# A change to a kernel

A Trainium2 kernel in Tile. Each change is traced through the code before it is run; then its result is given, and at the end why.

## The inputs

The reference program's inputs, by name, type and shape:

~~~text
x: float32 [6250, 512]
src: int32 [100000]
dst: int32 [100000]
node_vec1: float32 [6250, 1]
L0_gnn_W1: float32 [512, 8]
L0_gnn_b1: float32 [8]
L0_gnn_gamma: float32 [8]
L0_gnn_beta: float32 [8]
L0_gnn_W2: float32 [8, 512]
L0_gnn_b2: float32 [512]
L0_ffn_w_gate: float32 [1408, 512]
L0_ffn_w_up: float32 [1408, 512]
L0_ffn_w_down: float32 [512, 1408]
L1_gnn_alpha: float32 []
L1_gnn_W: float32 [512, 512]
L1_gnn_b: float32 [512]
L1_ffn_switch_w: float32 [16, 512]
L1_ffn_switch_b: float32 [16]
L1_ffn_expert_w: float32 [16, 512, 512]
L1_ffn_expert_b: float32 [16, 512]
~~~

## The kernel

This version passes the check below. Parts that the changes do not touch are left out, as marked.

~~~python
from contextlib import ExitStack
from itertools import chain, islice
import concourse.bass as bass
import concourse.tile as tile
from concourse import mybir
from concourse.masks import make_identity
from concourse._compat import with_exitstack
F32 = mybir.dt.float32
BF16 = mybir.dt.bfloat16
F16 = mybir.dt.float16
F32R = mybir.dt.float32r
U8 = mybir.dt.uint8
# ... lines 13 to 16 left out
PSUM = bass.MemoryType.PSUM
DRAM = bass.MemoryType.DRAM
P = 128
N = 6250
D = 512
DC = D // P
NT = -(-N // P)
NP = NT * P
NTAIL = N - (NT - 1) * P
E = 100000
ET = -(-E // P)
ETAIL = E - (ET - 1) * P
H = 8
F = 1408
FC = F // P
NX = 16
CAP = int(1.2 * N / NX)
SLOTS = 512
EPS = 1e-5
GROUP = 8
SB = SLOTS // P
GE = 16
NG = NT + 1
NE = NG * GE
TW = 2 * H
TSCALE = 2.0 ** 8
XSCALE = 2.0 ** 11
X0SCALE = 2.0 ** 8
WSCALE = 2.0 ** 14
HSCALE = 2.0 ** -3
BIG = 1.5 * 2.0 ** 23
NL = 13
# ... lines 49 to 57 stand in the diff
XG = 9
MO = 2
XN = 2
OB = 2
CW = 1
BLOCKS = 28
# ... lines 64 to 70 left out
LATE_T = 47
FIRST_AT = 1
PER_SLOT = 6
FIRST_R = (0, 2)
LAST_R = (0, 1)
# ... lines 76 to 84 stand in the diff
    return NTAIL if t == NT - 1 else P
def edges(t):
    return ETAIL if t == ET - 1 else P
def group(i):
    return (i + 8) // GE
def tiles_of(g):
    return list(range(max(0, GE * g - 8), min(GE * g + 8, ET)))
def base(i):
    return min(max(8 * i - 64, 0), N + P - 1 - (N - 1) % P - P)
# ... lines 94 to 106 left out
):
    nc = tc.nc
    vec, act, pe, pool, sp = nc.vector, nc.scalar, nc.tensor, nc.gpsimd, nc.sync
    const = ctx.enter_context(tc.tile_pool(name="const", bufs=1))
    dram = ctx.enter_context(tc.tile_pool(name="dram", bufs=1, space=DRAM))
    t1 = dram.tile([NQ, TW], F16, name="t1")
# ... lines 113 to 119 left out
    ident = const.tile([P, P], F32, name="ident")
# ... lines 121 to 128 left out
    dw = const.tile([P, NE], F16, name="dw")
    vec.memset(dw, -1.0)
    iota_w = const.tile([P, P, 4], F16, name="iota_w")
    vec.tensor_copy(iota_w, iota_f[:, :P].rearrange("p (w o) -> p w o", o=1).to_broadcast([P, P, 4]))
    dinv = const.tile([P, NT], F32, name="dinv")
    cinv = const.tile([P, NT], F32, name="cinv")
# ... lines 135 to 140 left out
    def rsqrt(pl, o, v):
        n, k = v.shape
        i = pl.tile([P, k], I32, name=f"rs_i{k}")[:n]
        vec.tensor_scalar(i, v.bitcast(I32), 1, None, op0=ALU.logical_shift_right)
        y0 = pl.tile([P, k], F32, name=f"rs_y{k}", bufs=2)[:n]
        vec.tensor_scalar(y0.bitcast(I32), i, -1, 0x5F3759DF, op0=ALU.mult, op1=ALU.add)
        for it in range(3):
            a = pl.tile([P, k], F32, name=f"rs_a{k}")[:n]
            vec.scalar_tensor_tensor(a, y0, -0.5, y0, op0=ALU.mult, op1=ALU.mult)
            vec.tensor_tensor(a, a, v, op=ALU.mult)
            y1 = o if it == 2 else pl.tile([P, k], F32, name=f"rs_y{k}", bufs=2)[:n]
            vec.scalar_tensor_tensor(y1, a, 1.5, y0, op0=ALU.add, op1=ALU.mult)
            y0 = y1
    def ln_stats(pl, srcs, power=None):
        k = len(srcs)
        ag = pl.tile([P, k, 2], F32, name=f"ln_ag{k}")
        for j, s in enumerate(srcs):
            st = pl.tile([P, 6], F32, name="ln_st", bufs=4)
            vec.bn_stats(st, s)
            vec.bn_aggr(ag[:, j, :], st)
        mv = pl.tile([P, 3, k], F32, name=f"ln_mv{k}")
# ... lines 162 to 170 left out
    def transpose4(ps, s, name="tp", bufs=1):
        tp = ps.tile([P, DC, P], F32, name=name, bufs=bufs)
        for c in range(DC):
            pe.transpose(tp[:, c, :], s[:, c * P:(c + 1) * P], ident)
        return tp
    def col(v, shape):
        return v.rearrange("p (t o) -> p t o", o=1).to_broadcast(shape)
    def split3(pl, o, v, shape, name):
        for s in range(3):
            vec.tensor_copy(o[:, :, s, :], v)
            if s < 2:
                vec.tensor_tensor(v, v, o[:, :, s, :], op=ALU.subtract)
    def split2(o, v, scale):
        vec.tensor_scalar(o[:, :, 0, :], v, scale, None, op0=ALU.mult)
        vec.scalar_tensor_tensor(o[:, :, 1, :], v, scale, o[:, :, 0, :], op0=ALU.mult, op1=ALU.subtract)
    def one_hots(pl, g, bufs):
        o = pl.tile([P, 4, P, 4], F16, name="oh", bufs=bufs)
        vec.tensor_tensor(o, iota_w.rearrange("p (o w) k -> p o w k", o=1).to_broadcast([P, 4, P, 4]),
                          dw[:, g * GE:(g + 1) * GE].rearrange("p (a o k) -> p a o k", o=1, k=4).to_broadcast([P, 4, P, 4]),
                          op=ALU.is_equal)
        return o
    pidx = const.tile([P, QC], F32, name="pidx")
# ... lines 193 to 201 stand in the diff
            for i in tiles_of(g):
                if which(i):
                    if batches and batches[-1][-1] == i - 1 and len(batches[-1]) < nb:
                        batches[-1].append(i)
                    else:
                        batches.append([i])
            res = []
            for bt in batches:
                k, i0 = len(bt), bt[0]
                w = k * P
                hr = scratch(0)[:, :nb * P].bitcast(F16).rearrange("p (c e) -> p c e", c=2)
# ... lines 213 to 219 stand in the diff
                    d = scratch(1)[:, :nb * P].bitcast(F16).rearrange("p (c e) -> p c e", c=2)
                    for c in range(na, QC):
                        act.activation(d[:, c - na, :w], hr[:, 0, :w], AF.Abs, bias=npidx[:, c:c + 1])
                    act.activation(oq[:, na:, :w], d[:, :QC - na, :w], AF.Relu, scale=-1.0, bias=1.0)
                pg = bank().rearrange("p (k w) -> p k w", w=P)
                for q in range(k):
                    for c in range(QC):
# ... lines 227 to 232 left out
        def take_products(res, msgs):
# ... lines 234 to 238 left out
            for bt, pg in res:
                k, c = len(bt), bt[0] + 8
                for l in (8, 4, 2, 1):
# ... lines 242 to 246 left out
                    vec.copy_predicated(o, col(lo_bit[:, l.bit_length() - 1, c:c + k], [P, k, w]), pg[:, :k, l * H:l * H + w])
                q += k
            m2 = wk.tile([P, most, 2, H], F16, name="m2", bufs=3)[:, :n]
            split2(m2, m32, 1.0)
            q = 0
            for bt, _ in res:
# ... lines 253 to 259 stand in the diff
        for j, i in enumerate(tiles_of(g)):
            if not which(i):
                continue
            n = edges(i)
            pool.indirect_dma_start(
                out=msg[:n, j, :], out_offset=None, in_=table[:, :],
# ... lines 266 to 280 left out
    wp = wpool.enter_context(tc.tile_pool(name="wp", bufs=1))
    wq = [wp.tile([P, c, n], F16, name=f"w{m}h") for m, (c, n) in enumerate(((DC, F), (DC, F), (FC, D)))]
    wdl = wp.tile([P, FC, D], F16, name="w2l")
    wm = wp.tile([P, 3], F32, name="wm")
    rwm = wp.tile([P, 3], F32, name="rwm")
    sT = wp.tile([P, 2, DC, FC], F32, name="sT")
# ... lines 287 to 291 left out
    lo_bit = wp.tile([P, 4, NE], U8, name="lo_bit")
# ... lines 293 to 302 left out
    w1_s = gp.tile([P, DC, H], F32, name="w1_s")
    sp.dma_start(w1_s, w1.rearrange("(c p) h -> p c h", p=P))
    for i, r in enumerate((b1, gamma, beta)):
# ... lines 306 to 311 stand in the diff
        if full:
            eng.dma_start(xt[:, :full, :], x[blk[0] * P:(blk[0] + full) * P, :].rearrange("(k p) d -> p k d", p=P))
        if last:
            vec.memset(xt[:, full, :], 0.0)
            eng.dma_start(xt[:NTAIL, full, :], x[(NT - 1) * P:, :])
        return xt
    A, B = 8, ET + 8
    with tc.tile_pool(name="a_ps", bufs=2, space=PSUM) as ps, \
            tc.tile_pool(name="a_x", bufs=4) as xp, \
            tc.tile_pool(name="a_wk", bufs=3) as wk:
# ... lines 322 to 327 left out
        w13 = wk.tile([P, DC, 3 * H + 1], BF16, name="w13", bufs=1)
        split3(wk, w13[:, :, :3 * H].rearrange("p c (s h) -> p c s h", s=3), w1_s, None, "w1")
        vec.memset(w13[:, :, 3 * H:], 1.0)
        ones_b = wk.tile([P, P], BF16, name="ones_b", bufs=1)
        vec.memset(ones_b, 1.0)
        csum = wk.tile([P, 1, H], F32, name="csum", bufs=1)
# ... lines 334 to 340 stand in the diff
            pool.iota(t, pattern=[[per, NG], [0, GE]], base=-per, channel_multiplier=0)
            return t.rearrange("p g j -> p (g j)")[:, A:B]
        ti = wk.tile([P, NE], I32, name="ti", bufs=1)
# ... lines 344 to 351 stand in the diff
        vec.tensor_tensor(d16[:, 1, A:B], tj[:, A:B], pattern("pat_8", 8), op=ALU.subtract)
        pc = ps.tile([16, 8 * (NG + 2)], F32, name="pc", bufs=1)
        zero_psum(pc)
        def count(g):
# ... lines 356 to 358 left out
            eng = COUNT_ENGINES[g % len(COUNT_ENGINES)]
            getattr(nc, eng).tensor_tensor(o[:, :, :, :k], iota_c.rearrange("p w (m k) -> p w m k", m=2)[:, :, :, :k],
                              d16[:, :, a:a + k].rearrange("p (o m) k -> p o m k", o=1).to_broadcast([P, 16, 2, k]),
                              op=ALU.is_equal)
            for j, i in enumerate(ts):
                n = edges(i)
                pe.matmul(pc[:, 8 * g:8 * g + 16], o[:n, :, 0, j], o[:n, :, 1, j], start=False, stop=True,
                          skip_group_check=True)
        degs = []
# ... lines 368 to 374 stand in the diff
            dt = wk.tile([q, 4, 16], F32, name="dt", bufs=1)
            vec.tensor_copy(dt, pd[:q, :, :16])
            pool.dma_start(deg_d.rearrange("(c h) l -> h c l", c=4), dt)
            dr = wk.tile([NT, P], F32, name="dr", bufs=1)
            pool.dma_start(dr, deg_d.rearrange("(t h) l -> t (h l)", t=NT))
            degs.append(dr)
        def roots():
            dr, = degs
            vr = wk.tile([NT, 4, P], F32, name="vr", bufs=1)
            vec.tensor_scalar(vr[:, 0, :], dr, 1.0, None, op0=ALU.add)
# ... lines 385 to 400 stand in the diff
            r = wk.tile([P, NT], F32, name="r0")[:, :k]
            vec.tensor_tensor(r, rs0[:, a:e], dinv[:, a:e], op=ALU.mult)
            hv = hs1[:, a:e, :]
            m = wk.tile([P, NT, H], F32, name="m0")[:, :k, :]
            vec.tensor_tensor(m, col(nm[:, a:e], sh), csum.to_broadcast(sh), op=ALU.mult)
            vec.scalar_tensor_tensor(hv, hv, 1.0 / X0SCALE, m, op0=ALU.mult, op1=ALU.add)
            vec.tensor_tensor(hv, hv, col(r, sh), op=ALU.mult)
            hp = hp1[:, a:e]
            split2(hp, hv, TSCALE)
            sp.dma_start(t1[a * P:e * P, :].rearrange("(k p) w -> p k w", p=P),
                          hp.rearrange("p k s h -> p k (s h)"))
        spl = getattr(nc, SPLIT_ENGINE)
        def quotient(o, v):
            spl.tensor_scalar(o, v, -float(NL // 2), 1.0 / NL, op0=ALU.add, op1=ALU.mult)
            spl.tensor_scalar(o, o, BIG, None, op0=ALU.add)
            spl.tensor_scalar(o, o, -BIG, None, op0=ALU.add)
        def split_src():
            sr = wk.tile([71, 11 * P], I32, name="sr", bufs=1)
            pool.dma_start(sr, src_r.rearrange("(q r) -> q r", q=71))
            hq = wk.tile([71, 11 * P], F32, name="hq", bufs=1)
            spl.tensor_copy(hq, sr)
            quotient(hq, hq)
            hh_ = wk.tile([71, 11 * P], F16, name="hh_", bufs=1)
            spl.tensor_copy(hh_, hq)
            pool.dma_start(hi_d[0].rearrange("(q r) e -> q (r e)", q=71), hh_)
            hh2 = wk.tile([71, 11 * P], F16, name="hh2", bufs=1)
            spl.tensor_scalar(hh2, hh_, -float(P), None, op0=ALU.add)
            pool.dma_start(hi_d[1].rearrange("(q r) e -> q (r e)", q=71), hh2)
            hf = wk.tile([P, NE], F32, name="hf", bufs=1)
            lo_f = wk.tile([P, NE], F32, name="lo_f", bufs=1)
            spl.tensor_copy(lo_f[:, A:B], src_i[:, A:B])
            quotient(hf[:, A:B], lo_f[:, A:B])
# ... lines 433 to 468 stand in the diff
                        pe.matmul(ph[:, j, :], xq[:, c, :], w13[:, c], start=(c == 0 and q == 0),
                                  stop=(c == DC - 1 and q == 1))
            vec.tensor_scalar(nm[:, bs_], ph[:, :k, 3 * H], -1.0 / (X0SCALE * D), None, op0=ALU.mult)
            vec.tensor_reduce(hs1[:, bs_, :], ph[:, :k, :3 * H].rearrange("p k (s h) -> p k h s", s=3), AX.X, ALU.add)
# ... lines 473 to 483 stand in the diff
        ones = cw.tile([P, P], F32, name="ones")
        vec.memset(ones, 1.0)
        def spread_max(o, v):
            pm = ps.tile([P, 512], F32, name="q_pm", bufs=1)
            pe.transpose(pm[:1, :P], v, ident)
# ... lines 489 to 514 left out
        def quantize():
# ... lines 516 to 535 left out
            vec.tensor_tensor(s2[:, 1], sc, s2[:, 0], op=ALU.subtract)
            yield
            for b in range(DC):
                for s, o in enumerate((wq[2], wdl)):
                    qs = wk.tile([P, FC, P], F16, name="q_qs", bufs=2)
# ... lines 541 to 552 stand in the diff
            mu = wk.tile([P, NB], F32, name="mu")[:, :k]
            rs = wk.tile([P, NB], F32, name="rs")[:, :k]
            sh = [P, k, H]
            vec.tensor_tensor(hb, s[:, :k, :], col(dinv[:, a:e], sh), op=ALU.mult)
            vec.tensor_tensor(hb, hb, rowc[:, 0:1, :].to_broadcast(sh), op=ALU.add)
            vec.tensor_reduce(mu, hb, AX.X, ALU.add)
            vec.tensor_scalar(mu, mu, 1.0 / H, None, op0=ALU.mult)
            vec.tensor_tensor(hb, hb, col(mu, sh), op=ALU.subtract)
# ... lines 561 to 567 stand in the diff
            vec.tensor_scalar(hb, hb, 0.0, None, op0=ALU.max)
            vec.tensor_tensor(hb, hb, col(dinv[:, a:e], sh), op=ALU.mult)
            hp = hp2[:, a:e]
            split2(hp, hb, TSCALE)
            sp.dma_start(t2[a * P:e * P, :].rearrange("(k p) w -> p k w", p=P),
# ... lines 573 to 584 stand in the diff
            msgs = gather_group(wk, g, t1, lambda i: not by_product(i))
            take_products(ready, msgs)
            ready = ahead
            acc = open_group(ps, g, hp1)
            for i in tiles_of(g):
                scatter(i, msgs[i], oh, acc)
            st = wk.tile([TW, 2 * P], F32, name="st", bufs=3)
            act.copy(st, acc)
            if g >= QUANT_FROM:
# ... lines 594 to 605 stand in the diff
    gnn.close()
    sizes = SIZES
    BL, t = [], 0
    for k in sizes:
        BL.append(list(range(t, t + k)))
# ... lines 611 to 613 left out
    fw = ffn.enter_context(tc.tile_pool(name="f_w", bufs=1))
    early = {i for g, js in enumerate(EARLY) for i in tiles_of(g) if (i + 8) % GE in js}
    KZ = 2 * 32 + TW + 1
# ... lines 617 to 621 left out
    def ask(g):
        while asked[0] <= min(g, NG - 1):
            msgs.update(gather_group(fw, asked[0], t2, lambda i: i not in early))
            asked[0] += 1
    carry = [None]
# ... lines 627 to 637 stand in the diff
            for g in range(first, blk[-1] + 2):
                ask(g)
                box = {}
                def start(g=g, box=box):
                    if g < len(EARLY):
                        take_products(ready.pop(g), msgs)
                    box["oh"] = one_hots(wk, g, 2)
                    box["acc"] = open_group(ps, g, hp2)
                def end(g=g, box=box):
                    acc = box["acc"]
                    if g:
                        j = g - 1 - blk[0]
                        s32 = wk.tile([TW, P], F32, name="s32")
                        vec.tensor_tensor(s32, acc[:, :P], carry[0], op=ALU.add)
                        vec.tensor_copy(aT[:TW, j, :], s32)
                        vec.tensor_copy(aT[32:32 + TW, j, :], s32)
                        vec.tensor_tensor(aT[64:64 + TW, j, :], s32, aT[:TW, j, :], op=ALU.subtract)
                    if g < NG - 1:
                        carry[0] = fw.tile([TW, P], F32, name="carry", bufs=2)
# ... lines 657 to 690 stand in the diff
            z = wk.tile([P, D], F32, name="z")
            act.activation(z, pz, AF.Relu, scale=dz[:, t:t + 1])
            vec.scalar_tensor_tensor(xt[:, j, :], z, sf[:, t:t + 1], xt[:, j, :], op0=ALU.mult, op1=ALU.add,
                                     accum_out=sx[:, j:j + 1])
        def norms(xt, js, sx):
            k = len(js)
            mv = wk.tile([P, 3, k], F32, name=f"mv{k}")
            nm = wk.tile([P, 2, k], F32, name=f"nm{k}")
            vec.tensor_scalar(nm[:, 0, :], sx, -1.0 / D, None, op0=ALU.mult)
            for q, j in enumerate(js):
                sq = wk.tile([P, D], F32, name="xn")
                act.activation(sq, xt[:, j, :], AF.Square, bias=nm[:, 0, q:q + 1], accum_out=nm[:, 1, q:q + 1])
            vec.tensor_scalar(mv[:, 0, :], nm[:, 1, :], 1.0 / D, EPS, op0=ALU.mult, op1=ALU.add)
            rsqrt(wk, mv[:, 1, :], mv[:, 0, :])
            vec.tensor_tensor(mv[:, 2, :], nm[:, 0, :], mv[:, 1, :], op=ALU.mult)
            return mv
        def two_parts(xt, mv, j, q):
            xn = wk.tile([P, D], F32, name="xn")
            ln_apply(xn, xt[:, j, :], mv, q)
            row = wk.tile([P, 2, D], F16, name="row")
            act.activation(row[:, 0, :], xn, AF.Copy, scale=XSCALE)
            vec.scalar_tensor_tensor(row[:, 1, :], xn, XSCALE, row[:, 0, :], op0=ALU.mult, op1=ALU.subtract)
            return row.rearrange("p s d -> p (s d)")
        def preparation(bi, first):
            blk = BL[bi]
            aT = aTs[bi % 2]
# ... lines 717 to 731 stand in the diff
            return box, steps, one, two
        dh, dl = wq[2], wdl
        def unit(f, k, box, hh, hl):
            w = k * P
            fs = slice(f * P, (f + 1) * P)
            p = [ps.tile([P, 4 * P], F32, name="big", bufs=6)[:, :w] for _ in range(2)]
# ... lines 738 to 757 left out
        def finish(blk, xt, js, sx):
# ... lines 759 to 761 left out
            for q, j in enumerate(js):
                t = blk[j]
                sp.dma_start(tab_d[t * P:(t + 1) * P, :], two_parts(xt, mvo, j, q))
                xs = wk.tile([P, D], F32, name="xs")
                act.activation(xs, xt[:, j, :], AF.Identity, scale=rs1[:, q:q + 1], bias=mvo[:, 2, q:q + 1])
                sp.dma_start(xs_d[t * P:(t + 1) * P, :], xs)
        def downward(blk, xt, hh, hl):
            k = len(blk)
            for j in range(k):
                po = ps.tile([P, D], F32, name="big", bufs=6)
                for f in range(FC):
                    for s, (a, b) in enumerate(((hh, dh), (hh, dl), (hl, dh))):
                        pe.matmul(po, a[:, f, j * P:(j + 1) * P], b[:, f, :], start=(f == 0 and s == 0),
                                  stop=(f == FC - 1 and s == 2))
                    if f < FC - 1:
                        yield
                js = [j - j % 2] if j == k - 1 and not j % 2 else [j - j % 2, j - j % 2 + 1]
                if j % 2 == 0:
                    so = wk.tile([P, len(js)], F32, name=f"so{len(js)}")
                vec.scalar_tensor_tensor(xt[:, j, :], po, fd, xt[:, j, :], op0=ALU.mult, op1=ALU.add,
                                         accum_out=so[:, j % 2:j % 2 + 1])
# ... lines 783 to 795 stand in the diff
            more = bi + 1 < len(BL)
            if more:
                box2, steps, one, two = preparation(bi + 1, blk[-1] + 2)
                ask(blk[-1] + 9)
            else:
                steps, one, two = [], [], []
            hh = wk.tile([P, FC, 4 * P], F16, name="hh")
            hl = wk.tile([P, FC, 4 * P], F16, name="hl")
            work = iter(steps)
            c0, c1, f1, f2 = next(v for b, v in PLAN if bi >= b)
            n = -(-len(steps) // ((c1 - c0) * 2 * DC))
            kd = len(BL[bi - 1]) if bi else 0
            done = [0, 0]
            def between():
                done[0] += 1
                while done[1] * (2 * DC * FC - 6) < done[0] * kd * FC:
                    done[1] += 1
                    next(down, None)
                if done[0] > c0 * 2 * DC:
                    for s in islice(work, n):
                        s()
            for f in range(FC):
# ... lines 818 to 824 stand in the diff
                old = new
                if f >= f1:
                    for s in one[(f - f1) * 2:(f - f1 + 1) * 2]:
                        s()
# ... lines 829 to 844 stand in the diff
    inv = ctx.enter_context(tc.tile_pool(name="inv", bufs=1))
    V = NX * SB
# ... lines 847 to 852 left out
    sent = []
    def experts(lst, blocks, top, room, piece, banks):
# ... lines 855 to 864 left out
        def turn(s):
            if s in blocks:
                tp, py = banks(s)
# ... lines 868 to 877 left out
        for _ in range(TURNED):
            yield
        for s in blocks:
# ... lines 881 to 895 left out
            st = pool.indirect_dma_start(
# ... lines 897 to 901 left out
    with tc.tile_pool(name="e_ps", bufs=1, space=PSUM) as ps, \
            tc.tile_pool(name="e_w", bufs=1) as ew, \
            tc.tile_pool(name="e_wk", bufs=1) as wk:
        def half(src):
            for c in range(0, DC, CW):
                st = wk.tile([P, CW, D], F32, name="st")
# ... lines 908 to 913 left out
        def whole(name, shape, pattern, base=0, per=0):
# ... lines 915 to 944 left out
        before = ew.tile([P, P], F32, name="before")
# ... lines 946 to 948 left out
        vec.tensor_scalar(fill, fill, float(CAP), None, op0=ALU.min)
        mhalf = ew.tile([P, 1], F32, name="mhalf")
        vec.memset(mhalf, -0.5)
        z = ew.tile([P, 8], F32, name="z")
        done = z[:, 7:8]
# ... lines 954 to 966 left out
        vec.tensor_scalar(ab, ab, al, None, op0=ALU.mult)
# ... lines 968 to 978 left out
        def make_list(lst, n, full):
            ig, isc, ips, ev = lst
            count, nb, u, over, place = (z[:, q:q + 1] for q in range(5))
# ... lines 982 to 990 left out
            pl = ps.tile([P, 9, NX], F32, name="pr")
# ... lines 992 to 1020 left out
        def tile_(t, ag):
            aT = wk.tile([P, DC, P], F32, name="aT")
# ... lines 1023 to 1039 left out
            xn = wk.tile([P, D], F32, name="xn3", bufs=XN)
            vec.scalar_tensor_tensor(x3, pw, sc[:, t:t + 1], x3, op0=ALU.mult, op1=ALU.add)
            mv = ln_stats(wk, [x3], mhalf if t >= LATE_T else None)
# ... lines 1043 to 1047 left out
            tp = ps.tile([P, 2 * DC, P], F16, name="tph")
            for c in range(2 * DC):
                pe.transpose(tp[:, c, :], xhl[:, c * P:(c + 1) * P], ident_h)
            xT = wk.tile([P, 2 * DC, P], F16, name="xT")
# ... lines 1052 to 1069 left out
            oh = oh3[:, :NX]
# ... lines 1071 to 1127 left out
                r = wk.tile([P, 4, P, 4], F16, name="oh", bufs=OB).rearrange("p a b c -> p (a b c)").bitcast(F32)
# ... lines 1129 to 1131 left out
        def banks(k):
            if k == 2:
                return ps.tile([P, 2 * DC, P], F16, name="tph"), ps.tile([P, D], F32, name="pw")
# ... lines 1135 to 1146 left out
        with tc.manual_schedule(engines=MANUAL):
            for g in range(NG):
# ... lines 1149 to 1151 left out
                oh = one_hots(wk, g, OB)
# ... lines 1153 to 1189 left out
    with tc.If(more > BLOCKS):
        with tc.tile_pool(name="j_ps", bufs=2, space=PSUM) as ps, \
                tc.tile_pool(name="j_wk", bufs=2) as wk:
            for _ in experts(last_list, range(BLOCKS, V), NT * P, lambda s: (wk.tile([P, 2 * D], F32, name="r", bufs=8),),
# ... lines 1194 to 1197 left out
def whole_kernel(ctx, tc, x, src_m, src_t, dst_m, dst_t, sf_m, sf_t, src_r, wg_n, wu_n, wd_n, *rest):
    nc = tc.nc
    vec, sp = nc.vector, nc.sync
    top = ctx.enter_context(tc.tile_pool(name="top", bufs=1))
    src_i = top.tile([P, NE], I32, name="src_i")
    dst_i = top.tile([P, NE], I32, name="dst_i")
# ... lines 1204 to 1210 left out
def kernel(**inputs):
# ... lines 1212 to 1236 left out
    for name, a in given.items():
        a = np.ascontiguousarray(a)
        arrays[f"in_{name}_dram"] = a
        args.append(nc.dram_tensor(f"in_{name}_dram", a.shape, mybir.dt.from_np(a.dtype),
                                   kind="ExternalInput").ap())
    args.append(nc.dram_tensor("out_0_dram", (N, D), F32, kind="ExternalOutput").ap())
# ... lines 1243 to 1246 left out
~~~

## The check

Each version is built for the chip and then run in the instruction-level simulator with its race detector on. The run must end, and the outputs must be finite and agree with the reference within bounds. A version can fail by a data race, a semaphore race, a deadlock, NaN or inf, wrong values, a read of memory that it has not written, or a refusal by the build. The simulator fills memory that was never written with NaN and refuses most reads of bytes that still belong to an earlier tile. Tile gives a tile its slot at its first write; tiles of one tag take their slots in the order in which the code first writes them, while other ready work may be reordered; a deadlock over slots is found when the kernel is built. The race detector takes semaphore waits and drains, with what follows from them, as order. Queue order serves between TensorE's matmuls and transposes, except in the row-tile case below; on another engine it does not order a compute instruction's write after an earlier compute instruction's read, whatever the distance. It also counts as data races, when nothing orders them, two engines on one PSUM bank and 32-partition quadrant, reads included; two matmuls from different row tiles of one tiling mode into one bank and quadrant; and two Pool instructions in which different Q7 cores both read or both write the same 16 partitions, the cores being counted from each operand's start partition. A wait on an engine's compute instruction covers its earlier compute instructions. Most reads of SBUF or PSUM bytes last written under another tensor's name are refused, padding included.

## Change 1, to the kernel above

~~~diff
--- before.py
+++ after.py
@@ -1,4 +1,4 @@
-from contextlib import ExitStack
+from contextlib import ExitStack, nullcontext
 from itertools import chain, islice
 import concourse.bass as bass
 import concourse.tile as tile
@@ -49,9 +49,17 @@
 QC = 4
 NQ = P * QC * NL
 HALF = (4, 5, 6, 7, 12, 13, 14, 15)
-PRODUCT = (HALF + (0, 1),)
+PRODUCT = (HALF + (0, 1),) * 9 + (HALF,)
 EARLY = [HALF] * 6
 ON_ACT = (2, 3)
+ON_ACT_LATE = (2, 2)
+LATE_G = 28
+ENDS = (9, 18, 27, 36, 45, 49)
+WZ_AT = 3
+ON_ACT2 = 2
+OH_LATE = 0
+OH_PIECES = 1
+SPARE = 8
 NBATCH = 4
 ESCALE = 2.0 ** 10
 WEVERY = 3
@@ -76,9 +84,9 @@
 LAST_P = (0, 0, 2)
 QUANT_FROM = 0
 COUNT_ENGINES = ('vector',)
-SPLIT_ENGINE = 'vector'
+SPLIT_ENGINE = 'gpsimd'
 MANUAL = {mybir.EngineType.PE}
-SIZES = [3, 3] + [4] * 10 + [3]
+SIZES = [3, 2] + [4] * 11
 BY_ACT = ((0,), (0,), (0,))
 PLAN = ((0, (0, 3, 3, 5)),)
 def rows(t):
@@ -183,19 +191,21 @@
     def split2(o, v, scale):
         vec.tensor_scalar(o[:, :, 0, :], v, scale, None, op0=ALU.mult)
         vec.scalar_tensor_tensor(o[:, :, 1, :], v, scale, o[:, :, 0, :], op0=ALU.mult, op1=ALU.subtract)
-    def one_hots(pl, g, bufs):
+    def one_hots(pl, g, bufs, pieces=1):
         o = pl.tile([P, 4, P, 4], F16, name="oh", bufs=bufs)
-        vec.tensor_tensor(o, iota_w.rearrange("p (o w) k -> p o w k", o=1).to_broadcast([P, 4, P, 4]),
-                          dw[:, g * GE:(g + 1) * GE].rearrange("p (a o k) -> p a o k", o=1, k=4).to_broadcast([P, 4, P, 4]),
-                          op=ALU.is_equal)
+        n = 4 // pieces
+        for a in range(0, 4, n):
+            vec.tensor_tensor(o[:, a:a + n], iota_w.rearrange("p (o w) k -> p o w k", o=1).to_broadcast([P, n, P, 4]),
+                              dw[:, g * GE + 4 * a:g * GE + 4 * (a + n)].rearrange("p (a o k) -> p a o k", o=1, k=4)
+                              .to_broadcast([P, n, P, 4]), op=ALU.is_equal)
         return o
     pidx = const.tile([P, QC], F32, name="pidx")
     pool.iota(pidx, pattern=[[P, QC]], base=0, channel_multiplier=1, allow_small_or_imprecise_dtypes=True)
     npidx = const.tile([P, QC], F32, name="npidx")
     vec.tensor_scalar(npidx, pidx, -1.0, None, op0=ALU.mult)
-    def products(wk, bank, table, which, nb, most, tab, scratch):
+    def products(wk, bank, table, which, nb, most, tab, scratch, on_act):
         tab = tab.rearrange("p (c l s h) -> p c l s h", c=QC, l=NL, s=2)
-        sp.dma_start(tab.rearrange("p c l s h -> p c (l s h)"),
+        loaded = sp.dma_start(tab.rearrange("p c l s h -> p c (l s h)"),
                      table.rearrange("(c p l) w -> p c (l w)", p=P, l=NL))
         def ask_products(g):
             batches = []
@@ -213,7 +223,7 @@
                 sp.dma_start(hr[:, :, :w], hi_d[:, i0:i0 + k, :].rearrange("(o c) k e -> o c (k e)", o=1).to_broadcast([P, 2, w]))
                 oq = wk.tile([P, QC, nb * P], F16, name="oq")
                 vec.tensor_scalar(oq[:, :2, :w], hr[:, :, :w], pidx[:, 0:1], None, op0=ALU.is_equal)
-                na = ON_ACT[k > 2]
+                na = on_act(g)[k > 2]
                 for c in range(2, na):
                     vec.tensor_scalar(oq[:, c, :w], hr[:, 0, :w], pidx[:, c:c + 1], None, op0=ALU.is_equal)
                 if na < QC:
@@ -253,7 +263,7 @@
                 for i in bt:
                     msgs[i] = m2[:, q].rearrange("p s h -> p (s h)")
                     q += 1
-        return ask_products, take_products
+        return ask_products, take_products, loaded.ins
     def gather_group(pl, g, table, which=lambda i: True):
         msg = pl.tile([P, GE, TW], F16, name="msg", bufs=6)
         res = {}
@@ -306,6 +316,11 @@
         act.dma_start(rowc[:, i, :], r.to_broadcast([P, H]))
     XB = [list(range(b, min(b + 4, NT))) for b in range(0, NT, 4)]
     def load_x(pl, blk, name, eng, bufs=None):
+        if blk == [NT - 1] and name == "xt":
+            xt = pl.tile([P, 1, D], F32, name="xt_last", bufs=1)
+            vec.memset(xt, 0.0)
+            eng.dma_start(xt[:NTAIL, 0, :], x[(NT - 1) * P:, :])
+            return xt
         xt = pl.tile([P, 4, D], F32, name=name, bufs=bufs)
         k, last = len(blk), blk[-1] == NT - 1
         full = k - last
@@ -334,7 +349,7 @@
         nm = wk.tile([P, NT], F32, name="nm", bufs=1)
         sv = wk.tile([P, NT], F32, name="sv", bufs=1)
         rs0 = wk.tile([P, NT], F32, name="rs0", bufs=1)
-        mhalf = wk.tile([P, 4], F32, name="mhalf", bufs=1)
+        mhalf = wk.tile([P, NT], F32, name="mhalf", bufs=1)
         vec.memset(mhalf, -0.5)
         def pattern(name, per):
             t = wk.tile([P, NG, GE], I32, name=name, bufs=1)
@@ -344,8 +359,7 @@
         tj = wk.tile([P, NE], I32, name="tj", bufs=1)
         bs = wk.tile([P, NE], I32, name="bs", bufs=1)
         pool.iota(bs, pattern=[[8, NE]], base=-P, channel_multiplier=0)
-        vec.tensor_scalar(bs, bs, 0, base(ET - 1), op0=ALU.max, op1=ALU.min)
-        vec.tensor_tensor(dw[:, A:B], dst_i[:, A:B], bs[:, A:B], op=ALU.subtract)
+        pool.tensor_scalar(bs, bs, 0, base(ET - 1), op0=ALU.max, op1=ALU.min)
         vec.tensor_scalar(ti[:, A:B], dst_i[:, A:B], 15, None, op0=ALU.bitwise_and)
         vec.tensor_copy(d16[:, 0, A:B], ti[:, A:B])
         vec.tensor_scalar(tj[:, A:B], dst_i[:, A:B], 4, None, op0=ALU.logical_shift_right)
@@ -368,7 +382,7 @@
         def degrees():
             dg = wk.tile([16, NP // 16], F32, name="dg", bufs=1)
             vec.tensor_copy(dg, pc[:, 8:8 + NP // 16])
-            pd = ps.tile([P, DC, P], F32, name="tp", bufs=3)
+            pd = ps.tile([P, DC, P], F32, name="tp", bufs=5)
             q = NP // 64
             for c in range(4):
                 pe.transpose(pd[:q, c, :16], dg[:, c * q:(c + 1) * q], ident[:16, :16])
@@ -385,16 +399,19 @@
             rsqrt(wk, vr[:, 1, :], vr[:, 0, :])
             vec.tensor_scalar(vr[:, 2, :], dr, 1.0, None, op0=ALU.max)
             vec.reciprocal(vr[:, 3, :], vr[:, 2, :])
-            pd2 = ps.tile([P, DC, P], F32, name="tp", bufs=3)
-            pe.transpose(pd2[:, 0, :NT], vr[:, 1, :], ident[:NT, :NT])
-            pe.transpose(pd2[:, 1, :NT], vr[:, 3, :], ident[:NT, :NT])
-            vec.tensor_copy(dinv, pd2[:, 0, :NT])
-            vec.tensor_copy(cinv, pd2[:, 1, :NT])
             vec.scalar_tensor_tensor(vr[:, 2, :], vr[:, 0, :], TSCALE, vr[:, 1, :], op0=ALU.mult, op1=ALU.mult)
             rd = wk.tile([NT, 2, P], F32R, name="rd", bufs=1)
             vec.tensor_copy(rd[:, 0, :], vr[:, 2, :])
             vec.tensor_tensor(rd[:, 1, :], vr[:, 2, :], rd[:, 0, :], op=ALU.subtract)
             pool.dma_start(rd_d.rearrange("s (t p) -> t s p", p=P), rd.bitcast(F32))
+            degs.append(vr)
+        def turn_roots():
+            vr = degs[1]
+            pd2 = ps.tile([P, DC, P], F32, name="tp", bufs=5)
+            pe.transpose(pd2[:, 0, :NT], vr[:, 1, :], ident[:NT, :NT])
+            pe.transpose(pd2[:, 1, :NT], vr[:, 3, :], ident[:NT, :NT])
+            vec.tensor_copy(dinv, pd2[:, 0, :NT])
+            vec.tensor_copy(cinv, pd2[:, 1, :NT])
         def send(a, e):
             k = e - a
             sh = [P, k, H]
@@ -433,36 +450,43 @@
             spl.scalar_tensor_tensor(lo_f[:, A:B], hf[:, A:B], -float(NL), lo_f[:, A:B], op0=ALU.mult, op1=ALU.add)
             lo_i = wk.tile([P, NE], U8, name="lo_i", bufs=1)
             spl.tensor_copy(lo_i[:, A:B], lo_f[:, A:B])
+            return lo_i
+        def bits(lo_i):
             for b in range(4):
-                spl.tensor_scalar(lo_bit[:, b, A:B], lo_i[:, A:B], b, 1, op0=ALU.logical_shift_right, op1=ALU.bitwise_and)
+                vec.tensor_scalar(lo_bit[:, b, A:B], lo_i[:, A:B], b, 1, op0=ALU.logical_shift_right, op1=ALU.bitwise_and)
         todo = iter(range(NG))
+        powed = sent = 0
         for b, blk in enumerate(XB):
             if b + 4 < len(XB):
                 xts[b + 4] = load_x(xp, XB[b + 4], "xt", sp)
             if b == 3:
-                split_src()
+                pool.tensor_tensor(bs[:, A:B], dst_i[:, A:B], bs[:, A:B], op=ALU.subtract)
+                pool.tensor_copy(dw[:, A:B], bs[:, A:B])
+                lo_i = split_src()
             if b == 8:
                 load_weights(0)
                 pw1 = ps.tile([P, 4, 3 * H + 1], F32, name="ph")
                 for c in range(DC):
                     pe.matmul(pw1[:, 0, :], ones_b, w13[:, c, :], start=(c == 0), stop=(c == DC - 1))
                 vec.tensor_reduce(csum[:, 0, :], pw1[:, 0, :3 * H].rearrange("p (s h) -> p h s", s=3), AX.X, ALU.add)
-            for _ in range(7):
+            for _ in range(8):
                 g = next(todo, None)
                 if g is not None:
                     count(g)
-            if b == 8:
+            if b == 7:
                 degrees()
+            if b == 9:
+                roots()
             if b == 10:
-                roots()
+                turn_roots()
             k, xt = len(blk), xts.pop(b)
             bs_ = slice(blk[0], blk[0] + k)
             ph = ps.tile([P, 4, 3 * H + 1], F32, name="ph")
             for j, t in enumerate(blk):
-                tp = transpose4(ps, xt[:, j, :], bufs=3)
-                xh = wk.tile([P, DC, P], F16, name="xh")
+                tp = transpose4(ps, xt[:, j, :], bufs=5)
+                xh = wk.tile([P, DC, P], F16, name="xh", bufs=5)
                 act.activation(xh, tp, AF.Copy, scale=X0SCALE)
-                xl = wk.tile([P, DC, P], F16, name="xl")
+                xl = wk.tile([P, DC, P], F16, name="xl", bufs=5)
                 vec.scalar_tensor_tensor(xl, tp, X0SCALE, xh, op0=ALU.mult, op1=ALU.subtract)
                 for c in range(DC):
                     for q, xq in enumerate((xh, xl)):
@@ -473,11 +497,17 @@
             for j, t in enumerate(blk):
                 sq = wk.tile([P, D], F32, name="sq")
                 act.activation(sq, xt[:, j, :], AF.Square, bias=nm[:, t:t + 1], accum_out=sv[:, t:t + 1])
-            vec.tensor_scalar(sv[:, bs_], sv[:, bs_], 1.0 / D, EPS, op0=ALU.mult, op1=ALU.add)
-            pool.tensor_tensor(rs0[:, bs_], sv[:, bs_], mhalf[:, :k], op=ALU.pow)
+            if b in (8, 10, 12):
+                ps_ = slice(powed, blk[0] + k)
+                powed = ps_.stop
+                vec.tensor_scalar(sv[:, ps_], sv[:, ps_], 1.0 / D, EPS, op0=ALU.mult, op1=ALU.add)
+                pool.tensor_tensor(rs0[:, ps_], sv[:, ps_], mhalf[:, ps_], op=ALU.pow)
             if b == 10:
-                send(0, 44)
-        send(44, NT)
+                bits(lo_i)
+            if b in (10, 12):
+                with tc.high_priority():
+                    send(sent, blk[0] + k)
+                sent = blk[0] + k
     with tc.tile_pool(name="c_ps", bufs=2, space=PSUM) as ps, \
             tc.tile_pool(name="c_w", bufs=1) as cw, \
             tc.tile_pool(name="c_wk", bufs=3) as wk:
@@ -541,12 +571,13 @@
                     vec.tensor_tensor(qs, q[:, b, :].rearrange("p (f n) -> p f n", f=FC), col(s2[:, s, b, :], [P, FC, P]), op=ALU.mult)
                     sp.dma_start_transpose(o[:, :, b * P:(b + 1) * P], qs.rearrange("p f n -> p (f n)"))
                     yield
-        NB = 8
+        NB = max(e - a for a, e in zip((0,) + ENDS, ENDS))
+        mhalf = cw.tile([P, NB], F32, name="mhalf")
+        vec.memset(mhalf, -0.5)
         unit_s = cw.tile([TW, H], F32, name="unit_s")
         vec.tensor_tensor(unit_s, ident[:TW, :H], ident[:TW, H:2 * H], op=ALU.add)
         vec.tensor_scalar(unit_s, unit_s, 1.0 / TSCALE, None, op0=ALU.mult)
-        def finish1(b, s):
-            a, e = b * NB, min((b + 1) * NB, NT)
+        def finish1(a, e, s):
             k = e - a
             hb = wk.tile([P, NB, H], F32, name="hb")[:, :k, :]
             hc = wk.tile([P, NB, H], F32, name="hc")[:, :k, :]
@@ -561,7 +592,10 @@
             vec.tensor_tensor(hc, hb, hb, op=ALU.mult)
             vec.tensor_reduce(mu, hc, AX.X, ALU.add)
             vec.tensor_scalar(mu, mu, 1.0 / H, EPS, op0=ALU.mult, op1=ALU.add)
-            rsqrt(wk, rs, mu)
+            if e == NT:
+                pool.tensor_tensor(rs, mu, mhalf[:, :k], op=ALU.pow)
+            else:
+                rsqrt(wk, rs, mu)
             vec.tensor_tensor(hb, hb, col(rs, sh), op=ALU.mult)
             vec.tensor_tensor(hb, hb, rowc[:, 1:2, :].to_broadcast(sh), op=ALU.mult)
             vec.tensor_tensor(hb, hb, rowc[:, 2:3, :].to_broadcast(sh), op=ALU.add)
@@ -573,12 +607,13 @@
                          hp.rearrange("p k s h -> p k (s h)"))
         def by_product(i):
             return i < ET - 1 and (i + 8) % GE in PRODUCT[group(i) * len(PRODUCT) // NG]
-        ask_products, take_products = products(wk, lambda: ps.tile([P, NBATCH * P], F32, name="pg", bufs=16 // NBATCH), t1, by_product, NBATCH, GE,
+        ask_products, take_products, _ = products(wk, lambda: ps.tile([P, NBATCH * P], F32, name="pg", bufs=16 // NBATCH), t1, by_product, NBATCH, GE,
                                                cw.tile([P, QC * NL * TW], F16, name="tab"),
-                                               lambda q: wk.tile([P, NBATCH * P], F32, name=("hr", "hr_d")[q]))
+                                               lambda q: wk.tile([P, NBATCH * P], F32, name=("hr", "hr_d")[q]),
+                                               lambda g: ON_ACT if g < LATE_G else ON_ACT_LATE)
         quant = quantize()
         ready = ask_products(0)
-        sums, prev = None, None
+        sums, prev, a = None, None, 0
         for g in range(NG):
             ahead = ask_products(g + 1) if g + 1 < NG else []
             oh = one_hots(wk, g, 3)
@@ -594,12 +629,14 @@
                 next(quant, None)
             if g:
                 t = g - 1
-                if t % NB == 0:
+                if t == a:
                     sums = ps.tile([P, NB, H], F32, name="sums", bufs=1)
-                pe.matmul(sums[:, t % NB, :], prev[:, P:], unit_s, start=True, stop=False)
-                pe.matmul(sums[:, t % NB, :], st[:, :P], unit_s, start=False, stop=True)
-                if t % NB == NB - 1 or t == NT - 1:
-                    finish1(t // NB, sums)
+                pe.matmul(sums[:, t - a, :], prev[:, P:], unit_s, start=True, stop=False)
+                pe.matmul(sums[:, t - a, :], st[:, :P], unit_s, start=False, stop=True)
+                if t + 1 in ENDS:
+                    with tc.high_priority():
+                        finish1(a, t + 1, sums)
+                    a = t + 1
             prev = st
         for _ in quant:
             pass
@@ -627,11 +664,12 @@
     with tc.tile_pool(name="f_ps", bufs=1, space=PSUM) as ps, \
             tc.tile_pool(name="f_x", bufs=3) as xp, \
             tc.tile_pool(name="f_wk", bufs=2) as wk, tc.manual_schedule(engines=MANUAL):
-        ask_products, take_products = products(
+        ask_products, take_products, loaded = products(
             wk, lambda: ps.tile([P, 512], F32, name="big", bufs=6), t2, lambda i: i in early, 2,
-            max(len(js) for js in EARLY), dst_i.bitcast(F16)[:, :QC * NL * TW], lambda q: wk.tile([P, D], F32, name=("xs", "z")[q]))
+            max(len(js) for js in EARLY), dst_i.bitcast(F16)[:, :QC * NL * TW], lambda q: wk.tile([P, D], F32, name=("xs", "z")[q]), lambda g: (ON_ACT2,))
         ready = {}
-        def conv_steps(wk, ps, blk, first, aT):
+        first_made = []
+        def conv_steps(wk, ps, blk, first, aT, alone=None):
             def ask_early(g):
                 if g < len(EARLY) and g not in ready:
                     ready[g] = ask_products(g)
@@ -641,7 +679,8 @@
                 def start(g=g, box=box):
                     if g < len(EARLY):
                         take_products(ready.pop(g), msgs)
-                    box["oh"] = one_hots(wk, g, 2)
+                    with tc.issue_after(first_made[0]) if first_made and OH_LATE else nullcontext():
+                        box["oh"] = one_hots(wk, g, 2, OH_PIECES)
                     box["acc"] = open_group(ps, g, hp2)
                 def end(g=g, box=box):
                     acc = box["acc"]
@@ -657,34 +696,14 @@
                         act.copy(carry[0], acc[:, P:])
                 yield lambda g=g: ask_early(g)
                 yield lambda g=g: ask_early(g + 1)
+                if alone and g >= 2:
+                    yield lambda g=g: alone(g - 2)
                 yield start
                 for i in tiles_of(g):
                     yield lambda i=i, box=box: scatter(i, msgs.pop(i), box["oh"], box["acc"])
                 yield end
-        wz = wk.tile([P, D], F32, name="xn")[:KZ]
-        vec.memset(wz, 0.0)
-        for r in (0, 32, 64):
-            for q in range(2):
-                sp.dma_start(wz[r + q * H:r + (q + 1) * H, :], w2)
-            sp.dma_start(wz[r + TW:r + TW + 1, :], b2)
-        wzr = fw.tile([KZ, D], F32R, name="wzr")
-        wzh = fw.tile([KZ, D], F32R, name="wzh")
-        vec.tensor_copy(wzh, wz)
-        vec.tensor_copy(wzr, wz)
-        vec.tensor_tensor(wzr[32:64, :], wz[32:64, :], wzh[32:64, :], op=ALU.subtract)
-        dz = fw.tile([P, NT], F32, name="dz")
-        vec.tensor_scalar(dz, dinv, 1.0 / TSCALE, None, op0=ALU.mult)
-        sr = fw.tile([P, 2, DC - 1, FC], F32, name="sr")
-        vec.reciprocal(sr, sT[:, :, 1:, :])
-        vec.tensor_tensor(sr, sr, sT[:, :, :DC - 1, :], op=ALU.mult)
-        fc = fw.tile([P, 2, FC], F32, name="fc")
-        vec.tensor_scalar(fc[:, 0, :], sT[:, 0, DC - 1, :], 1.0 / XSCALE, None, op0=ALU.mult)
-        vec.tensor_scalar(fc[:, 1, :], sT[:, 1, DC - 1, :], rwm[:, 0:1], rwm[:, 1:2], op0=ALU.mult, op1=ALU.mult)
-        vec.tensor_scalar(fc[:, 1, :], fc[:, 1, :], HSCALE / (XSCALE * WSCALE * WSCALE), None, op0=ALU.mult)
-        fd = fw.tile([P, 1], F32, name="fd")
-        vec.tensor_tensor(fd, wm[:, 0:1], wm[:, 1:2], op=ALU.mult)
-        vec.tensor_tensor(fd, fd, wm[:, 2:3], op=ALU.mult)
-        vec.tensor_scalar(fd, fd, 1.0 / (HSCALE * WSCALE), None, op0=ALU.mult)
+            if alone:
+                yield lambda: alone(blk[-1])
         def prepare_x(xt, j, t, aT, sx):
             pz = ps.tile([P, D], F32, name="big", bufs=6)
             pe.matmul(pz, aT[:, j, :], wzr, start=True, stop=True)
@@ -704,12 +723,13 @@
             rsqrt(wk, mv[:, 1, :], mv[:, 0, :])
             vec.tensor_tensor(mv[:, 2, :], nm[:, 0, :], mv[:, 1, :], op=ALU.mult)
             return mv
+        made = [None]
         def two_parts(xt, mv, j, q):
             xn = wk.tile([P, D], F32, name="xn")
             ln_apply(xn, xt[:, j, :], mv, q)
             row = wk.tile([P, 2, D], F16, name="row")
             act.activation(row[:, 0, :], xn, AF.Copy, scale=XSCALE)
-            vec.scalar_tensor_tensor(row[:, 1, :], xn, XSCALE, row[:, 0, :], op0=ALU.mult, op1=ALU.subtract)
+            made[0] = vec.scalar_tensor_tensor(row[:, 1, :], xn, XSCALE, row[:, 0, :], op0=ALU.mult, op1=ALU.subtract)
             return row.rearrange("p s d -> p (s d)")
         def preparation(bi, first):
             blk = BL[bi]
@@ -717,15 +737,25 @@
             n0, n1 = blk[0] * P, (blk[-1] + 1) * P
             for r, q in ((0, 0), (32, 0), (64, 1)):
                 act.dma_start(aT[r + TW:r + TW + 1, :len(blk), :].rearrange("p k n -> p (k n)").bitcast(F32), rd_d[q:q + 1, n0:n1])
-            xt = load_x(xp, blk, "fx", sp, bufs=3)
+            with tc.issue_after(loaded):
+                xt = load_x(xp, blk, "fx", sp, bufs=3)
             k = len(blk)
             xT = wk.tile([P, 2 * DC, 4, P], F16, name="xT")
             box = {"x": xt, "xh": xT[:, :DC], "xl": xT[:, DC:]}
             sx = wk.tile([P, k], F32, name=f"sx{k}")
             def norm():
                 box["mv"] = norms(xt, range(k), sx)
+            def alone(j):
+                with tc.high_priority():
+                    prepare_x(xt, j, blk[j], aT, sx)
+                    mv = norms(xt, [j], sx[:, j:j + 1])
+                    sp.dma_start_transpose(xT[:, :, j, :], two_parts(xt, mv, j, 0))
+                    if j == k - 1:
+                        first_made.append(made[0].ins)
             def turn(j):
                 sp.dma_start_transpose(xT[:, :, j, :], two_parts(xt, box["mv"], j, j))
+            if bi == 0:
+                return box, iter(conv_steps(wk, ps, blk, first, aT, alone)), None
             one = [lambda j=j, t=t: prepare_x(xt, j, t, aT, sx) for j, t in enumerate(blk)] + [norm]
             two = [lambda j=j: turn(j) for j in range(k)]
             steps = list(conv_steps(wk, ps, blk, first, aT))
@@ -783,13 +813,36 @@
                 if j == js[-1]:
                     finish(blk, xt, js, so)
                 yield
-        box, steps, one, two = preparation(0, 0)
+        dz = fw.tile([P, NT], F32, name="dz")
+        vec.tensor_scalar(dz, dinv, 1.0 / TSCALE, None, op0=ALU.mult)
+        wzr = fw.tile([KZ, D], F32R, name="wzr")
+        wzh = fw.tile([KZ, D], F32R, name="wzh")
+        box, steps, each = preparation(0, 0)
         ask(BL[0][-1] + 4)
+        for step in islice(steps, WZ_AT):
+            step()
+        wz = wk.tile([P, D], F32, name="xn")[:KZ]
+        vec.memset(wz, 0.0)
+        for r in (0, 32, 64):
+            for q in range(2):
+                sp.dma_start(wz[r + q * H:r + (q + 1) * H, :], w2)
+            sp.dma_start(wz[r + TW:r + TW + 1, :], b2)
+        vec.tensor_copy(wzh, wz)
+        vec.tensor_copy(wzr, wz)
+        vec.tensor_tensor(wzr[32:64, :], wz[32:64, :], wzh[32:64, :], op=ALU.subtract)
         for step in steps:
             step()
-        with tc.high_priority():
-            for step in one + two:
-                step()
+        sr = fw.tile([P, 2, DC - 1, FC], F32, name="sr")
+        vec.reciprocal(sr, sT[:, :, 1:, :])
+        vec.tensor_tensor(sr, sr, sT[:, :, :DC - 1, :], op=ALU.mult)
+        fc = fw.tile([P, 2, FC], F32, name="fc")
+        vec.tensor_scalar(fc[:, 0, :], sT[:, 0, DC - 1, :], 1.0 / XSCALE, None, op0=ALU.mult)
+        vec.tensor_scalar(fc[:, 1, :], sT[:, 1, DC - 1, :], rwm[:, 0:1], rwm[:, 1:2], op0=ALU.mult, op1=ALU.mult)
+        vec.tensor_scalar(fc[:, 1, :], fc[:, 1, :], HSCALE / (XSCALE * WSCALE * WSCALE), None, op0=ALU.mult)
+        fd = fw.tile([P, 1], F32, name="fd")
+        vec.tensor_tensor(fd, wm[:, 0:1], wm[:, 1:2], op=ALU.mult)
+        vec.tensor_tensor(fd, fd, wm[:, 2:3], op=ALU.mult)
+        vec.tensor_scalar(fd, fd, 1.0 / (HSCALE * WSCALE), None, op0=ALU.mult)
         down, old = iter(()), iter(())
         for bi, blk in enumerate(BL):
             k = len(blk)
@@ -808,7 +861,7 @@
             done = [0, 0]
             def between():
                 done[0] += 1
-                while done[1] * (2 * DC * FC - 6) < done[0] * kd * FC:
+                while done[1] * (2 * DC * FC - 6 + SPARE) < done[0] * kd * FC:
                     done[1] += 1
                     next(down, None)
                 if done[0] > c0 * 2 * DC:
@@ -818,7 +871,11 @@
                 new = unit(f, k, box, hh, hl)
                 for q in range(2 * DC):
                     next(old if q % 4 < 2 else new, None)
+                    if f == 0 and q < 6:
+                        next(down, None)
                     if f == 0 and q == 5 and bi:
+                        for _ in down:
+                            pass
                         down = downward(*last)
                     if f or q >= 6:
                         between()
@@ -829,16 +886,12 @@
                 if f >= f2:
                     for s in two[(f - f2) * 2:(f - f2 + 1) * 2]:
                         s()
-            for _ in down:
-                pass
             for s in chain(work, one[(FC - f1) * 2:], two[(FC - f2) * 2:]):
                 s()
             last = (blk, box["x"], hh, hl)
             if more:
                 box = box2
-        for _ in old:
-            pass
-        for _ in downward(*last):
+        for _ in chain(old, down, downward(*last)):
             pass
     ffn.close()
     wpool.close()
~~~

### Trace

1. Hunks in order.
- Imports `nullcontext`; new constants `ENDS`, `WZ_AT`, `SPARE`, `ON_ACT_LATE`; `PRODUCT` has 10 entries; `SPLIT_ENGINE` becomes `'gpsimd'`; `SIZES` is [3, 2] + [4]*11.
- `one_hots` gains `pieces`; `products` gains `on_act` and returns `loaded.ins`.
- `load_x`: own tile `xt_last` for block [48].
- Phase a: `mhalf` is [P, NT]; the `bs` clamp and the `dw` write move to Pool; PSUM tag `tp` goes from 3 to 5 bufs; `roots` is split into `roots` and `turn_roots`; `bits` is split off onto VectorE; `count` runs 8 per block; pow and `send` run in larger slices.
- Phase c: `NB` = 9, finishes at `ENDS`, the last one by Pool pow.
- Phase f: block 0 is prepared per tile by `alone`; `wz`, `sr`, `fc`, `fd` move later; draining of `down` moves into the next block.

2. Constants. NT = 49, NG = 50, ET = 782, NE = 800, A:B = 8:790. `SIZES` sums to 3+2+44 = 49. `PRODUCT[group(i)*10//50]` reaches index 9 at group 49, in range. `ENDS` differences are 9,9,9,9,9,4, so NB = 9. `on_act(g)[k > 2]` gets the one-element `(ON_ACT2,)` in phase f, where nb = 2 keeps k ≤ 2 and the index at 0.

3. PSUM in `a_ps` (bufs=2): `tp` [P,4,128] fp32 is 2048 B, one bank, times 5; `pc` is 416 fp32, one bank; `ph` two banks. Total 8 of 8 on the printed lines. Lines 322 to 327 are left out and may hold more. In `c_ps`, `sums` grows to 72 fp32, still one bank.

4. Is everything counted before `degrees()`? At 8 per block, b = 0..6 issues 56 ≥ 50 groups; `degrees()` runs at b == 7. `roots()` at b == 9 unpacks `dr, = degs` with one entry, then appends `vr`; `turn_roots()` at b == 10 takes `degs[1]`. `dinv` is written there, ahead of `send` at the end of b == 10.

5. Slices of phase a. XB has 13 blocks, b = 12 is [48]. `ps_` is 0:36 at b = 8, 36:44 at b = 10, 44:49 at b = 12. `sv` columns of each slice come from the `accum_out` activations of blocks up to b. `send(0, 44)` reads `rs0[:, 0:44]`, both slices written; `send(44, 49)` follows the third. `csum` is written at b == 8. `mhalf[:, ps_]` lies inside the memset tile. `xt_last` has shape [P,1,D], is zeroed, then loaded on 106 rows, and only `xt[:, 0, :]` is read.

6. Work moved to Pool, operand by operand.
- `pool.tensor_scalar(bs, bs, 0, base(ET - 1), op0=ALU.max, op1=ALU.min)` follows `pool.iota(bs, ...)`: 128 partitions from 0, each core on its own 16, with Tile's dependency between them.
- `pool.tensor_tensor(bs, dst_i, bs, subtract)`: all int32. `pool.tensor_copy(dw[:, A:B], ...)` casts to fp16. `dw` is first read by `one_hots` in phase c, after this write.
- `split_src`: tiles of 71 partitions all start at partition 0, so core numbering agrees between operands. `quotient` uses `tensor_scalar` with add and mult; the GPSIMD Engine Reference of the Trainium skill says the ordinary elementwise path computes in fp32, which the `BIG` rounding needs.
- `spl.scalar_tensor_tensor(lo_f[:, A:B], hf[:, A:B], -float(NL), lo_f[:, A:B], op0=ALU.mult, op1=ALU.add)` now goes to Pool. Is this instruction legal there? Every other `scalar_tensor_tensor` printed in the kernel is written `vec.`. The Trainium skill names it only on its page VectorE: DVE Perf Modes, among the instructions whose input partitions the back end compares, and its GpSimd page lists `tensor_tensor`, `iota`, `memset`, `tensor_copy`, reductions and DMAs. Whether Pool has it, the Trainium skill does not say. The diff moves the shift and `bitwise_and` of `bits` to `vec` while this line stays on `spl`. The question stays open, and it is met at build time.
- `spl.tensor_copy(lo_i, lo_f)` casts fp32 to uint8 on values 0..12, in SBUF. `bits(lo_i)` reads only A:B, the written columns.

7. Phase c. t runs 0..48. `sums` is taken at t = 0, 9, 18, 27, 36, 45; `t - a` peaks at 8 < 9. At t = 1 `start=True` clears the bank's bits, but column group 0 is already closed. `finish1(45, 49, sums)` has k = 4 and e == NT; `rs`, `mu`, `mhalf[:, :4]` are all SBUF, so Pool touches no PSUM. `rsqrt` gets k = 9 throughout.

8. Block 0 of phase f: blk = [0,1,2], g = 0..3. `end(g)` writes `aT[:, g-1, :]`. `alone(0)` is yielded in g = 2, after `end(1)`; `alone(1)` in g = 3, after `end(2)`; `alone(2)` after `end(3)`. Each finds its column written. `WZ_AT` = 3 runs `ask_early(0)`, `ask_early(1)`, `start(0)`; `wzr` is then written, long before `alone(0)` reads it. `dz` is written before `preparation`. `sx[:, j:j+1]` comes from the `accum_out` in `prepare_x`. `sr`, `fc`, `fd` are written before the first `unit`. `OH_LATE` = 0 selects `nullcontext`.

9. Can tag `big` (6 bufs) lock up at block 0? `ask_early(0)` and `ask_early(1)` each hold 4 banks in batches of 2 for groups with 8 early tiles; group 0 has tiles 0..7, (i+8)%16 = 8..15, early 12..15, so 2 banks, group 1 has 4: six in all. `start(0)` frees 2. At g = 1 `ask_early(2)` asks for 4 before `start(1)` frees group 1's; that order is unchanged, but now `alone(0)` adds `pz` in g = 2, after `ask_early(3)` and before `start(2)`. Group 2 holds 4, group 3 wants 4, then `pz`: nine tiles. Their release by `take_products` needs group 2's matmuls, issued earlier on TensorE. But VectorE work of `alone(0)` needs `pz`, which needs slots freed by `start(2)`, written later. `MANUAL` holds only PE, and Tile may reorder other ready work, so `take_products(2)` can run first: 4 freed, group 3 completes with 4, `pz` takes a fifth. No cycle. At g = 3: group 3 holds 4, group 4 wants 4, `pz` one; the same release applies. `open_group` is left out.

10. The draining of `down`. With kd = 4, `downward` yields 11 per tile, 44 steps. `between` runs 88 − 6 = 82 times; the bound 82·44/90 = 40.1 gives 41 steps. The other 3 run in the next block at f == 0, q < 6, and the loop at q == 5 empties the generator. They read `hh`, `hl` of block bi−2 while block bi allocates the same tags with 2 bufs. Is the slot overwritten first? The first writes of `unit` come after its matmul yields, in lines 738 to 757, left out. `xt` has 3 bufs: the load for bi+1 is written in `preparation` before block bi−2's `finish` is traced; live are bi−2, bi−1, bi, so the fourth load needs the release of bi−2. `finish` stores through `sp` too; SP is not manual, so the load can be held back until the slot frees. At the end `chain(old, down, downward(*last))` drains all in order.

11. Weighing. Steps 4, 5, 7 and 8 close on printed lines. The slot pressure of steps 9 and 10 resolves if non-PE work reorders, leaving a possible deadlock. The first thing met is the build, where `scalar_tensor_tensor` is sent to Pool for the first time, an instruction documented only for VectorE; no printed line closes that. The forecast is a refusal by the build, with a pass next and a slot deadlock third.

Verdict before the run: the build refuses it (chance of passing: 36 in 100).

### Result

The version was refused by the build.

~~~text
ValueError: I-868: Engine Pool is invalid for TensorScalarPtr instruction. Must be DVE. A scalar_tensor_tensor runs only on the Vector engine (DVE), and the compiler refuses the program. Use nc.vector.scalar_tensor_tensor
  line 1297, in kernel: whole_kernel(tc, *args)
  line 1263, in whole_kernel: fast_kernel(tc, src_i, dst_i, src_r, x, sf_m, sf_t, *rest[:6], wg_n, wu_n, wd_n, *rest[9:])
  line 465, in fast_kernel: lo_i = split_src()
  line 450, in split_src: spl.scalar_tensor_tensor(lo_f[:, A:B], hf[:, A:B], -float(NL), lo_f[:, A:B], op0=ALU.mult, op1=ALU.add)
~~~

## Trying a fix

Step 6 found it. Line 450 issues `spl.scalar_tensor_tensor` with `SPLIT_ENGINE = 'gpsimd'`, and the message allows that only on DVE. A repair must form `lo_f - NL * hf` exactly; splitting it into two Pool instructions keeps the split on Pool. No other printed `scalar_tensor_tensor` leaves `vec`.

~~~diff
--- before.py
+++ after.py
@@ -448,5 +448,6 @@
             spl.tensor_copy(lo_f[:, A:B], src_i[:, A:B])
             quotient(hf[:, A:B], lo_f[:, A:B])
-            spl.scalar_tensor_tensor(lo_f[:, A:B], hf[:, A:B], -float(NL), lo_f[:, A:B], op0=ALU.mult, op1=ALU.add)
+            spl.tensor_scalar(hf[:, A:B], hf[:, A:B], -float(NL), None, op0=ALU.mult)
+            spl.tensor_tensor(lo_f[:, A:B], lo_f[:, A:B], hf[:, A:B], op=ALU.add)
             lo_i = wk.tile([P, NE], U8, name="lo_i", bufs=1)
             spl.tensor_copy(lo_i[:, A:B], lo_f[:, A:B])
~~~

`quotient` already passed the builder with `tensor_scalar` on Pool, and `tensor_tensor` is issued there too. The products are small integers, exact in fp32; `hf` has no later reader, and all operands start at partition 0. No tile or space is added. What the refusal may have hidden is a deadlock over the `big`, `hh` or `fx` slots in phase f, where lines are left out. A pass is the likelier outcome. Chance of passing: 72 in 100.

The patched version passed the check.

The run confirms the split: the build now takes `split_src`, and the slot deadlock feared over `big`, `hh` and `fx`, where the forecast rested partly on left-out lines, does not occur. The patch cures the fault. The remainder stays on Pool at the price of one more instruction and an overwritten `hf`, so no part of the change is given up. No other printed place needs the mend; the patched version was not run on a chip.

## Why change 1 failed

The rule that decides the case comes from the message: a `scalar_tensor_tensor` runs only on the Vector engine. What protected the line before was the constant: with `SPLIT_ENGINE = 'vector'` the alias `spl` named VectorE. The change moved the shift and `bitwise_and` of `bits` to `vec`, but left this line on the alias.

On a chip. The build refuses this version, so no program exists and nothing reaches a chip.

The trace in hindsight. Step 6 decided it, quoting the refused line and noting that all other printed `scalar_tensor_tensor` calls use `vec`. It left legality open; the message settled it. Step 1 is wrong that `send` runs in larger slices: it covers 0:44 and 44:49 before and after the change, and only the pow slices grow. The opening clause of step 9, 4 banks each for `ask_early(0)` and `ask_early(1)`, holds for group 1 only, and the same sentence corrects group 0 to 2. Steps 3, 9 and 10 rested partly on left-out lines (further tiles of `a_ps`, `open_group`, the body of `unit`), and steps 9 and 10 also on Tile reordering non-PE work. The patched version, which leaves all of that as it was, passed: the space of `a_ps` suffices, and the slot deadlock that step 11 kept possible does not occur.

To carry over. When a constant such as `SPLIT_ENGINE` switches the engine behind an alias, list every instruction issued through that alias and check each against the new engine; `scalar_tensor_tensor` runs only on VectorE, so this one either stays on `vec` or is replaced by instructions that Pool takes, here `tensor_scalar` plus `tensor_tensor`.
